# A change to a kernel

A Trainium2 kernel in Tile for eight cores. Each change is traced through the code before it is run; then its result is given, and at the end why.

## The inputs

From the reference program:

~~~python
kernel_name = 'mk_conv_seq_d4_conv_nhwc64_106bd7'
~~~

The reference program's inputs, by name, type and shape, before any split over the cores:

~~~text
x: bfloat16 [4, 64, 64, 64]
L0_conv_Wq: bfloat16 [64, 64]
L0_conv_bq: bfloat16 [64]
L0_conv_Wk: bfloat16 [64, 64]
L0_conv_bk: bfloat16 [64]
L0_conv_Wv: bfloat16 [64, 64]
L0_conv_bv: bfloat16 [64]
L0_conv_gamma: bfloat16 [1]
L1_conv_ln1_g: bfloat16 [64]
L1_conv_ln1_b: bfloat16 [64]
L1_conv_pw1_w: bfloat16 [64, 256]
L1_conv_pw1_b: bfloat16 [256]
L1_conv_dw_w: bfloat16 [3, 3, 1, 256]
L1_conv_dw_b: bfloat16 [256]
L1_conv_sca_w: bfloat16 [128, 128]
L1_conv_sca_b: bfloat16 [128]
L1_conv_pw2_w: bfloat16 [128, 64]
L1_conv_pw2_b: bfloat16 [64]
L1_conv_beta: bfloat16 [1, 1, 1, 64]
L1_conv_ln2_g: bfloat16 [64]
L1_conv_ln2_b: bfloat16 [64]
L1_conv_pw3_w: bfloat16 [64, 256]
L1_conv_pw3_b: bfloat16 [256]
L1_conv_pw4_w: bfloat16 [128, 64]
L1_conv_pw4_b: bfloat16 [64]
L1_conv_gamma: bfloat16 [1, 1, 1, 64]
L3_conv_g_W: bfloat16 [64, 32]
L3_conv_g_b: bfloat16 [32]
L3_conv_phi_W: bfloat16 [64, 32]
L3_conv_phi_b: bfloat16 [32]
L3_conv_theta_W: bfloat16 [64, 32]
L3_conv_theta_b: bfloat16 [32]
L3_conv_w_W: bfloat16 [32, 64]
L3_conv_w_b: bfloat16 [64]
L3_conv_gamma: bfloat16 [64]
L3_conv_beta: bfloat16 [64]
~~~

## The kernel

This version passes the check below. Parts that the changes do not touch are left out, as marked.

~~~python
import numpy as np
import ml_dtypes
import concourse.bass as bass
from concourse import mybir
F32 = mybir.dt.float32
BF = mybir.dt.bfloat16
AF = mybir.ActivationFunctionType
ALU = mybir.AluOpType
# ... lines 9 to 19 stand in the diff
    bf = ml_dtypes.bfloat16
    eye = np.eye(128, dtype=np.float32)
    C = np.eye(64, dtype=np.float32) - 1.0 / 64
    I64 = np.eye(64, dtype=np.float32)
    Z = np.zeros((64, 128), np.float32)
    IC = np.concatenate([I64, C], 1)
    ic = np.zeros((128, 2, 128), np.float32)
    ic[:64, 0] = IC
    ic[64:, 1] = IC
# ... lines 29 to 37 stand in the diff
    mk[7, 64:128, 5] = 0.0
    tap = np.ones((8, 10, 8, 64), np.float32)
# ... lines 40 to 56 left out
def kernel(tc, ins, outs):
    nc = tc.nc
    V, S, P, T = nc.vector, nc.scalar, nc.gpsimd, nc.tensor
# ... lines 60 to 62 left out
    c16_d = nc.inline_tensor(c16, name="c16t")
# ... lines 64 to 67 left out
    with ExitStack() as es:
        cp = es.enter_context(tc.sbuf_pool(name="cp", bufs=1))
        wp = es.enter_context(tc.sbuf_pool(name="wp", bufs=2))
        ep = es.enter_context(tc.sbuf_pool(name="ep", bufs=1))
        pp = es.enter_context(tc.psum_pool(name="pp", bufs=1))
        PID = {nc.sync: nc.sync.partition_id(), S: S.partition_id()}
        ppid = nc.gpsimd.partition_id()
        NE = 8
# ... lines 76 to 82 stand in the diff
            @property
            def t(s):
                return POOLS[s.kind][s.i][:]
            def f(s, *shape):
                a = s.t
                if len(shape) == 1:
                    return a[:, 0:shape[0]]
                n = int(np.prod(shape))
                names = "abcd"[:len(shape)]
                return a[:, 0:n].rearrange("p (%s) -> p %s" % (" ".join(names), " ".join(names)),
                                           **{c: v for c, v in zip(names, shape)})
            def h(s, *shape):
# ... lines 95 to 98 left out
                names = "abcd"[:len(shape)]
                return a[:, 0:n].rearrange("p (%s) -> p %s" % (" ".join(names), " ".join(names)),
                                           **{c: v for c, v in zip(names, shape)})
        class Node:
            pass
        nodes = []
        cur = {"prio": 0}
        def N(eng, cost, fn, deps=(), acq=(), rel=(), prio=None, lat=None, mode="f", at=0.0, cnt=None):
            n = Node()
            n.eng, n.cost, n.fn = eng, cost, fn
# ... lines 109 to 122 stand in the diff
                    w = n.rank + (0.0 if d.eng == n.eng and d.eng in "TS" else d.lat)
                    d.rank = max(getattr(d, "rank", 0.0), w)
            for n in nodes:
                n.prio = -n.rank
            rel_at = []
            eng_t = {}
            succ = {n.idx: [] for n in nodes}
            left = {}
            avail = {}
            for n in nodes:
# ... lines 133 to 142 left out
            order, t, done, pe_mode = [], t0, 0, [None]
            while done < len(nodes):
# ... lines 145 to 148 left out
                for e in cand:
# ... lines 150 to 152 left out
                    for n in cand[e]:
# ... lines 154 to 160 left out
                        key = n.prio
# ... lines 162 to 189 left out
                    order.append(n)
                    done += 1
                    progress = True
                if done == len(nodes):
# ... lines 194 to 196 left out
                assert nxt, "schedule is stuck"
                t = min(nxt)
            return order
# ... lines 200 to 222 stand in the diff
        P.dma_start(out=wqk[:, 1, :], in_=ins["L0_conv_Wk"][:, :])
        S.dma_start(out=idt[:], in_=c16_d[:, 0:128])
        P.dma_start(out=bq[:], in_=ins["L0_conv_bq"][:].unsqueeze(1))
        for hh in range(2):
            P.dma_start(out=wv[64 * hh:64 * hh + 64, :], in_=ins["L0_conv_Wv"][:, :])
        gam0 = ctile("gam0", [128, 1])
# ... lines 229 to 235 stand in the diff
        def ld(name, shape, pieces, eng=None, dt=BF):
            t = K[name] if name in K else ctile(name, shape, dt)
            for o, i in pieces(t):
                if eng is None:
                    N("P", 0.52, lambda o=o, i=i: P.dma_start(out=o, in_=i), prio=3)
                else:
                    eng.dma_start(out=o, in_=i)
            return t
        dww = ins["L1_conv_dw_w"]
        H2 = [slice(0, 64), slice(64, 128)]
# ... lines 246 to 256 left out
        for nm, w in (("mrow", 128), ("taps", 512)):
# ... lines 258 to 264 left out
        ld("scb", [128, 1], lambda t: [(t[:], L1("sca_b")[:].unsqueeze(1))])
# ... lines 266 to 268 left out
        ld("wl3", [128, 3, 32], lambda t: [(t[h, i, :], ins[f"L3_conv_{k}_W"][:, :]) for i, k in enumerate(("theta", "phi", "g")) for h in H2], nc.sync)
        ld("tb", [128, 1], lambda t: [(t[32 * g:32 * g + 32, :], ins["L3_conv_theta_b"][:].unsqueeze(1)) for g in range(4)])
        wwp16 = ctile("wwp16", [34, 64])
        V.memset(wwp16[:], 0.0)
# ... lines 273 to 279 stand in the diff
        xts = [ctile(f"xt{i}", [128, 32, 64]) for i in range(NB)]
        snds = [ctile("snd", [128, 33, 64])] * 2
        XHs = [ctile(f"XH{i}", [128, 9, 66]) for i in range(2)]
        atts = [ctile(f"att{i}", [128, 128]) for i in range(2)]
# ... lines 284 to 289 stand in the diff
        wtp = ctile("wtp", [128, 2, 128])
        wpg = ctile("wpg", [128, 2, 2, 32])
# ... lines 292 to 296 left out
            V.memset(agss[i][:, 128:264].rearrange("p (k f) -> p k f", k=4)[:, :, 32:33], 1.0)
        V.memset(ones[:], 1.0)
# ... lines 299 to 304 stand in the diff
                pt = s1.h(2, 64)
                for i in range(2):
                    T.transpose(pt[0:64, i, :], wqk[:, i, :], idb[0:64, 0:64])
            n = N("T", 0.3, f1, acq=[s1])
            def f2():
                wqkT = ctile("wqkT", [64, 2, 2, 64])
                V.tensor_copy(out=wqkT[:], in_=s1.h(2, 64)[0:64].unsqueeze(2).to_broadcast([64, 2, 2, 64]))
            n = N("V", 0.3, f2, [n], rel=[s1])
# ... lines 313 to 318 left out
            def f4():
                AA = ctile("AA", [128, 128])
                V.tensor_copy(out=AA[:], in_=s2.t[:, 0:128])
                for t in (wv, bv):
                    V.tensor_scalar(out=t[:], in0=t[:], scalar1=K["gam0"][:, 0:1], scalar2=None, op0=ALU.mult)
                bqk = ctile("bqk", [128, 1], F32)
                V.tensor_copy(out=bqk[:], in_=s2.t[:, 128:129])
            return N("V", 0.3, f4, [n], rel=[s2])
        def prep(b, qk, at):
            cur["prio"] = -0.3
            s = Slot("tp")
# ... lines 330 to 336 stand in the diff
                XO[b] = ctile(f"xo{b}", [128, 5, 64])
                V.tensor_copy(out=XO[b][:], in_=s.h(5, 64))
            n = N("V", 0.3, f, [n], rel=[s])
            def f():
                bcast(XT[b][:].rearrange("p (r a) h -> p r (a h)", r=8), XO[b][:, 0:4, :].rearrange("p a h -> p (a h)"))
            cps = [N("P", 0.4, f, [n], lat=2.0)]
            qn = []
            for par in range(2):
                s = Slot("tp")
# ... lines 346 to 370 left out
        def setup():
# ... lines 372 to 429 left out
            def go():
# ... lines 431 to 435 left out
                V.tensor_scalar(out=bm[:], in0=bm[:], scalar1=-1.0 / 64, scalar2=None, op0=ALU.mult)
                bcen = ctile("bcen", [128, 64], F32)
                V.tensor_scalar(out=bcen[:], in0=bf_[:, 0, :], scalar1=bm[:, 0:1], scalar2=None, op0=ALU.add)
                bx2 = ctile("bx2", [128, 64], F32)
                V.tensor_tensor(out=bx2[:], in0=bf_[:, 0, :], in1=bf_[:, 1, :], op=ALU.add)
            out_.append(N("V", 1.0, go, at=AT))
            def go():
                wl3 = g["wl3"]
                for hh in range(2):
# ... lines 445 to 451 stand in the diff
            return out_
        ED, S0, AGR, TH, X4, Y1 = {}, {}, {}, {}, {}, {}
        prev = {"T": None, "S": None}
# ... lines 455 to 461 stand in the diff
                S.activation(eview(), s.t, AF.Exp, **kw())
            m = N("S", cost, f, [n, prev["S"]], rel=[s], prio=0)
            prev["S"] = m
# ... lines 465 to 493 stand in the diff
        AG = [ctile(f"agr{b}", [128, 8, 264]) for b in range(NB)]
        MR = ctile("mr", [64, 8, 34], F32)
        CC = {}
        def open_main():
            CC["es"] = ExitStack()
            outs_ = [t[:] for t in xts + RCV + RM + GR + AG + [MR]]
            CC["cc"] = CC["es"].enter_context(tc.collective(replica_groups=G8, shared_outs=outs_, sems=len(outs_)))
            CC["sems"] = list(CC["cc"].sems)
# ... lines 502 to 508 stand in the diff
            inc = cc.remote_dma_broadcast_einops(dst, src, remote_sem=sem, **(kw or dict(repeat="R p f -> S p R f")))
            cc.wait_inc(sem, inc, acquire=[dst])
        def chain(eng, items, n):
            for c, f in items:
                n = N(eng, c, f, [n])
            return n
        def rsqrt(D, dst, v, n_, tag, n, mask=None):
            def a0():
                D["ri"] = wp.tile([128, n_], mybir.dt.int32, name="ri" + tag, bufs=3)
# ... lines 518 to 522 left out
            items = [(0.075, a0), (0.075, a1)]
# ... lines 524 to 536 left out
        def lnorm(D, s, view, n_, out_name, n, rel, mask=None, bias=None):
# ... lines 538 to 559 left out
        def tr2(D, src, dst, n):
            s = Slot("tp")
            def f():
                pt = s.h(2, 128)
                for p in range(2):
                    T.transpose(pt[:, p, :], D[src][:, 2 * p:2 * p + 2, :].rearrange("p a c -> p (a c)"), idb)
            n = N("T", 0.2, f, [n], acq=[s])
            def g():
# ... lines 568 to 574 stand in the diff
            groups = AVG[b]
            n_vs, first = [None] * 4, [None] * 4
            evs = []
            for gi, g in enumerate(groups):
                gs = slice(g[0], g[-1] + 1)
# ... lines 580 to 586 stand in the diff
                def fr(gs=gs):
                    V.reciprocal(out=D["rs"][:, gs], in_=D["st"][:, gs])
                def fv(gs=gs, ng=ng):
                    V.tensor_tensor(out=D["vs"][:, gs, :], in0=VB[b][:, gs, :], in1=D["rs"][:, gs].unsqueeze(2).to_broadcast([128, ng, 64]), op=ALU.mult)
                n = N("V", 0.09, f, [exp_n[(0, b), 4 * g[-1] + 3], p["v"]])
                nv = chain("V", [(0.09, fr), (0.08 + 0.067 * ng, fv)], n)
                for k in range(4):
                    s = Slot("tp")
                    n = nv if k == 0 else n_last
                    for mt in g:
# ... lines 597 to 603 stand in the diff
                            V.tensor_copy(out=snd[:, 8 * k:8 * k + 8, :], in_=s.f(8, 64))
                            return
                        if gi:
                            V.tensor_tensor(out=snd[:, 8 * k:8 * k + 8, :], in0=s.f(8, 64), in1=snd[:, 8 * k:8 * k + 8, :], op=ALU.add)
# ... lines 608 to 611 left out
                    n = N("V", 0.62, f, [n, first[k]], rel=[s])
                    first[k] = n
            evs = first
            rcv = RCV[b]
            def f():
# ... lines 617 to 623 stand in the diff
                return f
            n = chain("V", [(0.73, tree(4)), (0.4, tree(2)), (0.23, tree(1))], n)
            def f():
                D["x1"] = wp.tile([128, 5, 64], BF, name="x1")
                V.tensor_tensor(out=D["x1"][:].rearrange("p a h -> p (a h)"), in0=rcv[:, 0, :], in1=XO[b][:].rearrange("p a h -> p (a h)"), op=ALU.add)
            n_x1 = n = N("V", 0.23, f, [n])
            s = Slot("tp")
            def f(s=s):
                xc1 = s.f(6, 64)
                for half in range(2):
                    for q in range(3):
                        T.matmul(xc1[H2[half], 2 * q:2 * q + 2, :], D["x1"][:, q + 2 * half, :], cb, start=True, stop=True)
# ... lines 636 to 638 left out
            def f(s=s):
                ptr = s.h(5, 128)
                for j in range(5):
                    T.transpose(ptr[:, j, :], D["xh"][:, j:j + 2, :].rearrange("p a c -> p (a c)"), idb)
            n_tr = n = N("T", 0.3, f, [n], acq=[s])
            XH = XHs[b % 2]
            def f(s=s):
                V.tensor_copy(out=XH[:, 0:4, 1:65], in_=s.h(5, 2, 64)[:, 0:4, 0, :])
            def g(s=s):
                V.tensor_copy(out=XH[:, 4:9, 1:65], in_=s.h(5, 2, 64)[:, 0:5, 1, :])
# ... lines 649 to 655 left out
                def f():
                    T.matmul(so[1].f(8, 64), K["wcL"][0:64, dh, :], XH[0:64, 0:8, dh:dh + 64], start=False, stop=False)
                    T.matmul(so[0].f(8, 64), K["wcL"][64:128, dh, :], XH[64:128, 1:9, dh:dh + 64], start=False, stop=False)
                return f
            def conv(o, w, off, dh):
                def f():
                    T.matmul(so[o].f(8, 64), K[w][:, dh, :], XH[:, off:off + 8, dh:dh + 64], start=False, stop=(dh == 2))
# ... lines 663 to 669 left out
            n1 = n
# ... lines 671 to 673 left out
            def f():
                D["y2s"] = wp.tile([128, 512], BF, name="y2s")
                V.tensor_copy(out=D["y2s"][:], in_=so[1].t)
            n1 = N("V", 0.6, f, [n1], rel=[so[1]])
            def f():
                D["Y"] = wp.tile([128, 512], BF, name="Y")
                D["ysum"] = wp.tile([128, 1], F32, name="ysum")
                V.scalar_tensor_tensor(out=D["Y"][:], in0=so[0].t, scalar=1.0, in1=D["y2s"][:], op0=ALU.mult, op1=ALU.mult, accum_out=D["ysum"][:])
            n = N("V", 0.65, f, [n0, n1], rel=[so[0]])
# ... lines 683 to 689 stand in the diff
                    V.tensor_reduce(out=D["mnb"][:], in_=D["rm"][:].rearrange("p r f -> p (r f)"), axis=AX.X, op=ALU.add)
            n = N("V", 0.1, f, [n])
            sx, sp = Slot("tp"), Slot("tp")
            def f():
                T.matmul(sp.t[:, 0:1], K["scw"][:], D["mnb"][:], start=True, stop=True)
            n = N("T", 0.06, f, [n], acq=[sp, sx])
# ... lines 696 to 705 left out
            def f():
                D["w2s"] = wp.tile([128, 128], BF, name="w2s")
                V.scalar_tensor_tensor(out=D["w2s"][:], in0=K["w2ic"][:], scalar=sp.t[:, 0:1], in1=K["w2b"][:], op0=ALU.mult, op1=ALU.add)
            n = N("V", 0.2, f, [n], rel=[sp])
            def f():
                for w in range(8):
                    T.matmul(sx.f(4, 128)[H2[w // 4], w % 4, :], D["Y"][:, 64 * w:64 * w + 64], D["w2s"][:], start=False, stop=True, skip_group_check=True)
# ... lines 713 to 715 left out
            def f():
                D["x2"] = wp.tile([128, 4, 64], F32, name="x2")
                V.tensor_tensor(out=D["x2"][:], in0=sx.f(4, 128)[:, :, 0:64], in1=K["bx2"][:].unsqueeze(1).to_broadcast([128, 4, 64]), op=ALU.add)
# ... lines 719 to 728 left out
            n1 = N("T", 0.29, pw3(1), [n], acq=[sz[1]])
            n0 = N("T", 0.29, pw3(0), [n1], acq=[sz[0]])
            def f():
                D["z2s"] = wp.tile([128, 512], BF, name="z2s")
                V.tensor_scalar(out=D["z2s"][:], in0=sz[1].t, scalar1=K["b3"][:, 1:2], scalar2=None, op0=ALU.add)
            n1 = N("V", 0.6, f, [n1], rel=[sz[1]])
            def f():
                D["Z"] = wp.tile([128, 512], BF, name="Z")
                V.scalar_tensor_tensor(out=D["Z"][:], in0=sz[0].t, scalar=K["b3"][:, 0:1], in1=D["z2s"][:], op0=ALU.add, op1=ALU.mult)
# ... lines 738 to 746 left out
            def f(s=s):
                D["x3"] = wp.tile([128, 4, 64], BF, name="x3")
                V.tensor_tensor(out=D["x3"][:], in0=s.f(4, 64), in1=D["x2"][:], op=ALU.add)
# ... lines 750 to 759 left out
            n = N("T", 0.25, f, [n], acq=[s])
            def f(s=s):
                D["gs"] = wp.tile([64, 64], F32, name="gs")
                V.tensor_copy(out=D["gs"][:], in_=s.t[0:64, 0:64])
            n = N("V", 0.13, f, [n], rel=[s])
# ... lines 765 to 771 stand in the diff
            def g():
                D["nm"] = wp.tile([64, 1], F32, name="nm")
                V.tensor_reduce(out=D["nm"][:], in_=D["sc"][:], axis=AX.X, op=ALU.max, negate=True)
            n = chain("V", [(0.6, f), (0.13, g)], n)
            def f():
                D["ea"] = wp.tile([64, 64], F32, name="ea")
                D["sa"] = wp.tile([64, 1], F32, name="sa")
                S.activation(D["ea"][:], D["sc"][:], AF.Exp, bias=D["nm"][:, 0:1], accum_out=D["sa"][:])
            n = N("S", 0.35, f, [n], prio=-2)
            def f():
                D["ra"] = wp.tile([64, 1], F32, name="ra")
                V.reciprocal(out=D["ra"][:], in_=D["sa"][:])
            def g():
                D["at"] = wp.tile([64, 2, 64], BF, name="at")
                V.tensor_scalar(out=D["at"][:], in0=D["ea"][:].unsqueeze(1).to_broadcast([64, 2, 64]), scalar1=D["ra"][:, 0:1], scalar2=None, op0=ALU.mult)
            n = chain("V", [(0.075, f), (0.15, g)], n)
            s = Slot("tp")
            def f(s=s):
                T.transpose(s.h(64), D["at"][:].rearrange("p a b -> p (a b)"), idb[0:64, 0:64])
            n = N("T", 0.1, f, [n], acq=[s])
            bd = atts[b % 2]
            def f(s=s):
                for h in H2:
                    V.tensor_copy(out=bd[h, h], in_=s.h(64)[h, :])
            n = N("V", 0.2, f, [n], rel=[s])
            s = Slot("tp")
            def f(s=s):
# ... lines 799 to 805 stand in the diff
            s1, s2 = Slot("tp"), Slot("tp")
            def f():
                xt4 = D["xt4"]
                ppg = s2.t
                for k in range(4):
                    T.matmul(ppg[:, 128 + 32 * k:160 + 32 * k], xt4[:, k % 2, :], wpg[:, k // 2, 1, :], start=True, stop=True, skip_group_check=True)
                for k in range(4):
                    T.matmul(ppg[32 * k:32 * k + 32, 0:128], wpg[:, k // 2, 0, :], xt4[:, k % 2, :], start=True, stop=True, skip_group_check=True)
            n = N("T", 0.5, f, [n], acq=[s2])
            def f():
                for w2 in range(2):
                    T.matmul(s1.t[:, 256 * w2:256 * w2 + 256], wtp[:, w2, :], D["xt4"][:].rearrange("p a b -> p (a b)"), start=True, stop=True, skip_group_check=True)
            n1 = N("T", 0.3, f, [n], acq=[s1])
            def f():
                ags = agss[b % 2]
                ppg = s2.t
                V.tensor_copy(out=ags[:, 0:128], in_=ppg[:, 0:128])
                V.tensor_copy(out=ags[:, 128:264].rearrange("p (k f) -> p k f", k=4)[:, :, 0:32], in_=ppg[:, 128:256].rearrange("p (k f) -> p k f", k=4))
            n = N("V", 0.38, f, [n], rel=[s2])
# ... lines 825 to 836 stand in the diff
            D = {}
            if b in UM:
                sm = Slot("tp")
                for i in range(16):
                    def f(i=i):
# ... lines 842 to 851 stand in the diff
                        V.tensor_copy(out=D["ut"][64 * kk:64 * kk + 34, :], in_=sm.t[64 * kk:64 * kk + 34, :])
# ... lines 853 to 859 stand in the diff
                    def f(i0=i):
                        pn = sn.f(4, 34)
                        for i in range(i0, i0 + UG):
# ... lines 863 to 881 stand in the diff
                for nt in range(4):
                    T.matmul(s.t[0:34, 0:34], D["y1"][:, nt, :], D["y1"][:, nt, :], start=(nt == 0), stop=(nt == 3))
            n = N("T", 0.2, f, [n], acq=[s])
            def f(s=s):
                V.tensor_tensor(out=m2s[0:34, :], in0=s.t[0:34, 0:34], in1=m2s[0:34, :], op=ALU.add)
            n_m = N("V", 0.1, f, [n], rel=[s])
            s = Slot("tp")
            def f(s=s):
                for nt in range(4):
# ... lines 891 to 900 stand in the diff
            wwp, gb = K["wwp16"], K["gb"]
            def f():
# ... lines 903 to 909 stand in the diff
            n = N("V", 0.35, f, [n])
            s = Slot("tp")
            def f(s=s):
                T.matmul(s.t[0:34, 0:64], D["ms"][:], K["wwp"][:], start=True, stop=True)
            n = N("T", 0.3, f, [n], acq=[s])
            def f(s=s):
                D["tt"] = wp.tile([34, 2, 64], F32, name="tt")
                V.tensor_copy(out=D["tt"][:, 0, :], in_=s.t[0:34, 0:64])
                V.tensor_tensor(out=D["tt"][:, 1, :], in0=s.t[0:34, 0:64], in1=K["wwp"][:], op=ALU.mult)
            n = N("V", 0.25, f, [n], rel=[s])
            s = Slot("tp")
            def f(s=s):
                p2_ = s.f(2, 64)[0:34]
                T.matmul(p2_[:, 0, :], K["s34t"][:, 1, :], D["tt"][:, 0, :], start=True, stop=True)
                T.matmul(p2_[:, 1, :], K["s34t"][:, 0, :], D["tt"][:, 1, :], start=True, stop=True)
            n = N("T", 0.4, f, [n], acq=[s])
            def f(s=s):
                p2_ = s.f(2, 64)[0:34]
                st = wp.tile([34, 2, 64], F32, name="stt")
# ... lines 929 to 937 left out
            def f():
                D["sd"] = wp.tile([34, 64], F32, name="sdt")
                S.activation(D["sd"][:], D["vv"][:], AF.Sqrt)
            n = N("S", 1.6, f, [n])
            def f():
                st, sd = D["st"], D["sd"]
# ... lines 944 to 954 left out
            for b in range(NB):
                s = Slot("tp")
                def f(b=b, s=s):
                    pf = s.f(4, 64)
                    for nt in range(4):
                        w = (nt % 2) * 2 + nt // 2
# ... lines 961 to 967 stand in the diff
                    of = RCV[b][:, :, 0:256]
                    bcast(of, D["ob", b][:])
                    for half in range(2):
# ... lines 971 to 1010 stand in the diff
~~~

## The check

Each version is built for the chip and then run in the instruction-level simulator with its race detector on. The run must end, and the outputs must be finite and agree with the reference within bounds. A version can fail by a data race, a semaphore race, a deadlock, NaN or inf, wrong values, a read of memory that it has not written, or a refusal by the build. The simulator fills memory that was never written with NaN and refuses most reads of bytes that still belong to an earlier tile. Tile gives a tile its slot at its first write; tiles of one tag take their slots in the order in which the code first writes them, while other ready work may be reordered; a deadlock over slots is found when the kernel is built.

## Change 1, to the kernel above

~~~diff
--- before.py
+++ after.py
@@ -9,11 +9,11 @@
 AX = mybir.AxisListType
 G8 = [list(range(8))]
 NB = 4
-AVG = [((0, 1), (2, 3))] * 4
+AVG = [((0, 1, 2, 3),)] * 4
 UM = (0, 1, 2)
 UG = 2
 SWP, URG = 2.0, 0.7
-DBG = True
+OKLO, OKHI = 1e-25, 1e25
 def input_shard_spec():
     return {}
 def _consts():
@@ -29,9 +29,11 @@
     cb = np.zeros((128, 128), np.float32)
     cb[:64, :64] = C
     cb[64:, 64:] = C
-    p2 = np.zeros((128, 34), np.float32)
-    p2[0:34, :] = np.eye(34)
-    p2[64:98, :] = np.eye(34)
+    p2 = np.zeros((128, 36), np.float32)
+    p2[0:34, 0:34] = np.eye(34)
+    p2[64:98, 0:34] = np.eye(34)
+    for g in range(4):
+        p2[32 * g:32 * g + 32, 34 + g % 2] = 1.0
     c16 = np.concatenate([eye, ic.reshape(128, 256), cb, p2], 1).astype(bf)
     mk = np.ones((8, 128, 6), np.float32)
     mk[0, 0:64, 0] = 0.0
@@ -76,7 +78,7 @@
         Etiles = [ep.tile([128, 4096], BF, name=f"E{i}") for i in range(NE)]
         EPS = [pp.tile([128, 2, 512], F32, name=f"eps{i}") for i in range(2)]
         TPS = [pp.tile([128, 512], F32, name=f"tp{i}") for i in range(4)]
-        POOLS = {"E": Etiles, "eps": EPS, "tp": TPS}
+        POOLS = {"E": Etiles, "eps": EPS, "tp": TPS, "nm": []}
         class Slot:
             def __init__(s, kind):
                 s.kind, s.i = kind, None
@@ -109,14 +111,15 @@
             n.deps = [d for d in deps if d is not None]
             n.acq, n.rel = list(acq), list(rel)
             n.prio = cur["prio"] if prio is None else prio
-            n.lat = lat if lat is not None else {"V": 0.13, "T": 0.17, "S": 0.17, "P": 0.15, "D": 2.0}[eng]
+            n.lat = lat if lat is not None else {"V": 0.13, "T": 0.2, "S": 0.17, "P": 0.15, "D": 2.0}[eng]
             n.mode, n.at, n.is_exp = mode, at, False
-            n.cnt = cnt if cnt is not None else n.cost * 1950.0
+            n.cnt = cnt if cnt is not None else n.cost * 1365.0
             n.idx = len(nodes)
             nodes.append(n)
             return n
         def list_schedule(t0):
             free = {k: list(range(len(v))) for k, v in POOLS.items()}
+            free["nm"] = [0, 1]
             for n in reversed(nodes):
                 n.rank = getattr(n, "rank", 0.0) + n.cost
                 for d in n.deps:
@@ -200,23 +203,23 @@
         XL, XT, XO, QT, VB = {}, {}, {}, {}, {}
         K = {}
         def load_x(b, engs):
-            t = ctile(f"xl{b}", [64, 10, 64])
+            t = (K[f"xl{b // 2}"] if b % 2 else ctile(f"xl{b // 2}", [128, 10, 64]))[64 * (b % 2):64 * (b % 2) + 64]
             for e, (lo, n, off) in zip(engs, ((1, 8, 0), (0, 1, 63), (9, 1, 8))):
                 pid = PID[e]
                 w0 = pid * 8 if off == 0 else (pid * 8 + off) & 63
                 e.dma_start(out=t[:, lo:lo + n, :], in_=x[b, :, bass.ds(w0, n), :])
             XL[b] = t
         def ctile(name, shape, dt=BF):
-            t = cp.tile(shape, dt, name=name)
-            K[name] = t
-            return t
+            if name not in K:
+                K[name] = cp.tile(shape, dt, name=name)
+            return K[name]
         idt = ctile("idt", [128, 128])
         idb = idt[:]
         wqk = ctile("wqk", [64, 2, 64])
         wv = ctile("wv", [128, 64])
         bq = ctile("bq", [64, 1])
         bv = ctile("bv", [128, 64])
-        cst = ctile("cst", [128, 418])
+        cst = ctile("cst", [128, 420])
         ic, cb = cst[:, 0:256], cst[:, 256:384]
         load_x(0, (nc.sync, S, nc.sync))
         P.dma_start(out=wqk[:, 0, :], in_=ins["L0_conv_Wq"][:, :])
@@ -229,7 +232,7 @@
         P.dma_start(out=gam0[:], in_=_pb(ins["L0_conv_gamma"][:], 128))
         P.dma_start(out=bv[:], in_=_pb(ins["L0_conv_bv"][:], 128))
         load_x(1, (nc.sync,) * 3)
-        nc.sync.dma_start(out=cst[:], in_=c16_d[:, 128:546])
+        nc.sync.dma_start(out=cst[:], in_=c16_d[:, 128:548])
         for b in (2, 3):
             load_x(b, (nc.sync,) * 3)
         pw = {}
@@ -273,7 +276,7 @@
         nc.sync.dma_start(out=wwp16[0:32, :], in_=ins["L3_conv_w_W"][:, :])
         ld("gb", [34, 2, 64], lambda t: [(t[:, 0, :], _pb(ins["L3_conv_gamma"][:], 34)), (t[:, 1, :], _pb(ins["L3_conv_beta"][:], 34))])
         ld("s34t", [34, 2, 34], lambda t: [(t[:], s34_d[:, :, :])], dt=F32)
-        p2f = ctile("p2f", [128, 34], F32)
+        p2f = ctile("p2f", [128, 36], F32)
         wrm = ctile("wrm", [128, 1], F32)
         V.memset(wrm[:], 0.0)
         S.activation(wrm[:], wrm[:], AF.Exp)
@@ -284,6 +287,10 @@
         agss = [ctile(f"ags{i}", [128, 264]) for i in range(2)]
         ones = ctile("ones", [1, 16])
         m2s = ctile("m2s", [64, 34], F32)
+        chk = ctile("chk", [128, 32], F32)
+        ones_f = ctile("ones_f", [128, 1], F32)
+        V.memset(ones_f[:], 1.0)
+        RF = ctile("rf", [128, 8, 1], F32)
         utt = ctile("utt", [128, 512], F32)
         V.memset(utt[:], 0.0)
         w3p = ctile("w3p", [128, 2, 256])
@@ -299,6 +306,7 @@
         for t in (m2s, w3p, wtp, wpg):
             V.memset(t[:], 0.0)
         exp_n = {}
+        SAFE = [False]
         def fold_qk():
             s1, s2 = Slot("tp"), Slot("tp")
             def f1():
@@ -330,7 +338,7 @@
             def f():
                 pt = s.h(5, 64)
                 for j in range(5):
-                    T.transpose(pt[:, j, :], XL[b][:, 2 * j:2 * j + 2, :].rearrange("p a c -> p (a c)"), idb[0:64, 0:64])
+                    T.transpose(pt[:, j, :], XL[b][:, 2 * j:2 * j + 2, :].rearrange("p a c -> p (a c)"), idb[H2[b % 2], H2[b % 2]])
             n = N("T", 0.3, f, acq=[s], at=at)
             def f():
                 XT[b] = xts[b]
@@ -445,7 +453,7 @@
                     hs = H2[hh]
                     V.tensor_copy(out=wtp[hs, hh, :].rearrange("p (g d) -> p g d", g=4), in_=wl3[hs, 0, :].unsqueeze(1).to_broadcast([64, 4, 32]))
                     V.tensor_copy(out=wpg[hs, hh, :, :], in_=wl3[hs, 1:3, :])
-                V.tensor_copy(out=p2f[:], in_=cst[:, 384:418])
+                V.tensor_copy(out=p2f[:], in_=cst[:, 384:420])
                 wwp = ctile("wwp", [34, 64], F32)
                 V.tensor_copy(out=wwp[:], in_=wwp16[:])
             out_.append(N("V", 0.8, go, at=AT))
@@ -455,7 +463,7 @@
         bank = {}
         def exp_chunk(key, i, mm, deps, eslot, eview, kw, cost):
             s = Slot("eps")
-            n = N("T", 0.27, lambda: mm(s.t), [prev["T"]] + deps, acq=[s] + eslot, prio=0, mode=("r", "q")[key[0] // 3], cnt=(512, 256)[key[0] // 3])
+            n = N("T", 0.27, lambda: mm(s.t), [prev["T"]] + deps, acq=[s] + eslot, prio=0, mode="r", cnt=512)
             prev["T"] = n
             n.is_exp = True
             def f():
@@ -465,29 +473,90 @@
             exp_n[key, i] = m
         def l0_exps(b, p):
             ED[b] = [Slot("E") for _ in range(4)]
+            NM = {}
+            def energies(pe, mt, k):
+                for par in range(2):
+                    T.matmul(pe[:, par, :], QT[b][H2[par], mt, :], XT[b][H2[par], 8 * k:8 * k + 8, :], start=True, stop=True)
             for i in range(16):
                 mt, k = i // 4, i % 4
+                deps = ([p["q"][0]] if mt < 2 else [p["q"][1]]) + p["tr"]
+                if SAFE[0] and k == 0:
+                    n = prev["T"]
+                    for q in range(4):
+                        s = Slot("eps")
+                        n = N("T", 0.27, lambda s=s, mt=mt, q=q: energies(s.t, mt, q), [n, prev["S"]] + deps, acq=[s], mode="r")
+                        def f(s=s, mt=mt, q=q):
+                            if mt == 0 and q == 0:
+                                NM["mx"] = wp.tile([128, 4], F32, name="mx0")
+                                NM["nb"] = wp.tile([128, 4], F32, name="nb0")
+                            V.tensor_reduce(out=NM["mx"][:, q:q + 1], in_=s.t.rearrange("p a n -> p (a n)"), axis=AX.X, op=ALU.max)
+                        n = N("V", 1.1, f, [n], rel=[s])
+                    def f(mt=mt):
+                        V.tensor_reduce(out=NM["nb"][:, mt:mt + 1], in_=NM["mx"][:], axis=AX.X, op=ALU.max, negate=True)
+                    nmx = N("V", 0.1, f, [n])
+                if SAFE[0]:
+                    deps = deps + [nmx]
                 def mm(pe, mt=mt, k=k):
                     if mt == 0 and k == 0:
                         S0[b] = wp.tile([128, 4, 4], F32, name="s4")
-                    for par in range(2):
-                        T.matmul(pe[:, par, :], QT[b][H2[par], mt, :], XT[b][H2[par], 8 * k:8 * k + 8, :], start=True, stop=True)
-                deps = ([p["q"][0]] if mt < 2 else [p["q"][1]]) + p["tr"]
+                    energies(pe, mt, k)
                 exp_chunk((0, b), i, mm, deps, [ED[b][mt]] if k == 0 else [],
                           lambda mt=mt, k=k: ED[b][mt].t.rearrange("p (a n) -> p a n", a=2)[:, :, 512 * k:512 * k + 512],
-                          lambda mt=mt, k=k: dict(accum_out=S0[b][:, mt, k:k + 1]), 1.04)
+                          lambda mt=mt, k=k: dict(accum_out=S0[b][:, mt, k:k + 1], **({"bias": NM["nb"][:, mt:mt + 1]} if NM else {})), 1.04)
         EL = {}
+        def l3_max(b, dep, nr):
+            D = {}
+            n = prev["T"]
+            for i in range(16):
+                nt, kp, rh = i // 4, i // 2 % 2, i % 2
+                s = Slot("eps")
+                def f(s=s, nt=nt, kp=kp, rh=rh):
+                    for kk in range(2):
+                        T.matmul(s.t[:, kk, :], TH[b][kp][H2[kk], 128 * nt:128 * nt + 128], AGR[b][H2[kk], 4 * rh:4 * rh + 4, 0:128], start=True, stop=True)
+                n = N("T", 0.27, f, [n, prev["S"]] + dep, acq=[s], mode="r")
+                def f(s=s, i=i, nt=nt):
+                    if i == 0:
+                        D["mx"] = wp.tile([128, 4, 4], F32, name="mx3")
+                    V.tensor_reduce(out=D["mx"][:, nt, i % 4:i % 4 + 1], in_=s.t.rearrange("p a n -> p (a n)"), axis=AX.X, op=ALU.max)
+                n = N("V", 1.1, f, [n], rel=[s])
+            def f():
+                D["nb"] = wp.tile([128, 4], BF, name="nb3")
+                with nc.allow_low_precision("the row maximum rounded to bf16"):
+                    V.tensor_reduce(out=D["nb"][:], in_=D["mx"][:], axis=AX.X, op=ALU.max, negate=True)
+            n = N("V", 0.1, f, [n])
+            s = Slot("tp")
+            def f():
+                for kk in range(2):
+                    for nt in range(4):
+                        T.transpose(s.h(4, 128)[64 * kk:64 * kk + 1, nt, :], D["nb"][:, nt:nt + 1], idb)
+            n = N("T", 0.5, f, [n], acq=[s], mode="c")
+            def f():
+                row = nmrow(nr)
+                for kk in range(2):
+                    V.memset(row[64 * kk:64 * kk + 1, 512:640], 1.0)
+                    V.tensor_copy(out=row[64 * kk:64 * kk + 1, 0:512], in_=s.h(512)[64 * kk:64 * kk + 1, :])
+            return [N("V", 1.5, f, [n], acq=[nr], rel=[s])]
+        def nmrow(nr):
+            return K[f"xl{nr.i}"][:].rearrange("p a c -> p (a c)")
         def l3_exps(b, dep):
             EL[b] = [Slot("E") for _ in range(4)]
+            nr = Slot("nm")
+            if SAFE[0]:
+                dep = dep + l3_max(b, dep, nr)
+            safe = SAFE[0]
             for i in range(16):
                 r, kp = i // 2, i % 2
                 def mm(pe, r=r, kp=kp):
                     for kk in range(2):
-                        ks = slice(32 * (2 * kp + kk), 32 * (2 * kp + kk) + 32)
-                        T.matmul(pe[:, kk, :], AGR[b][ks, r, 0:128], TH[b][ks, :], start=True, stop=True)
+                        T.matmul(pe[:, kk, :], AGR[b][H2[kk], r, 0:128], TH[b][kp][H2[kk], :], start=True, stop=not safe)
+                        if safe:
+                            row = nmrow(nr)[64 * kk:64 * kk + 1, :]
+                            T.matmul(pe[:, kk, :], row[:, 512:640], row[:, 0:512], start=False, stop=True)
                 exp_chunk((3, b), i, mm, dep, [EL[b][i // 4]] if i % 4 == 0 else [],
                           lambda i=i: EL[b][i // 4].t.rearrange("p (q n) -> p q n", q=4)[:, i % 4, :].rearrange("p (a n) -> p a n", a=2),
                           lambda: {}, 0.91)
+            if safe:
+                prev["S"].rel.append(nr)
         RCV = [ctile(f"rcv{b}", [128, 8, 320]) for b in range(NB)]
         RM = [ctile(f"rm{b}", [128, 8, 1], F32) for b in range(NB)]
         GR = [ctile(f"gr{b}", [64, 8, 64], F32) for b in range(NB)]
@@ -502,7 +571,7 @@
         def open_final():
             CC["es"].close()
             CC["es"] = ExitStack()
-            CC["cc"] = CC["es"].enter_context(tc.collective(replica_groups=G8, shared_outs=[t[:, :, 0:256] for t in RCV], sems=NB))
+            CC["cc"] = CC["es"].enter_context(tc.collective(replica_groups=G8, shared_outs=[t[:, :, 0:256] for t in RCV] + [RF[:]], sems=NB + 1))
             CC["sems"] = list(CC["cc"].sems)
         def bcast(dst, src, **kw):
             cc, sem = CC["cc"], CC["sems"].pop(0)
@@ -568,7 +637,7 @@
                 D[dst] = wp.tile([128, 2, 128], BF, name="tro", bufs=3)
                 V.tensor_copy(out=D[dst][:], in_=s.h(2, 128))
             return N("V", 0.2, g, [n], rel=[s])
-        def mid(b, p, setup_nodes):
+        def mid(b, p, setup_nodes, gate):
             cur["prio"] = -1 + 0.1 * b
             D = {}
             snd = snds[b % 2]
@@ -580,7 +649,7 @@
                 ng = len(g)
                 def f(gi=gi, gs=gs):
                     if gi == 0:
-                        D["st"] = wp.tile([128, 4], F32, name="st")
+                        D["st"] = chk[:, 4 * b:4 * b + 4]
                         D["rs"] = wp.tile([128, 4], F32, name="rs")
                         D["vs"] = wp.tile([128, 4, 64], BF, name="vs")
                     V.tensor_reduce(out=D["st"][:, gs], in_=S0[b][:, gs, :], axis=AX.X, op=ALU.add)
@@ -597,7 +666,7 @@
                         def f(k=k, s=s, mt=mt, g=g):
                             for par in range(2):
                                 T.matmul(s.t[H2[par], :], D["vs"][:, mt, :], ED[b][mt].t[:, 2048 * par + 512 * k:2048 * par + 512 * k + 512], start=(mt == g[0]), stop=(mt == g[-1]))
-                        n = N("T", 0.265, f, [n], acq=[s] if mt == g[0] else [], rel=[ED[b][mt]] if k == 3 else [], mode="c", cnt=1024)
+                        n = N("T", 0.265, f, [n], acq=[s] if mt == g[0] else [], rel=[ED[b][mt]] if k == 3 else [], mode="c", cnt=512)
                     n_last = n
                     def f(k=k, s=s, gi=gi):
                         if gi == 0 and len(groups) > 1:
@@ -617,7 +686,7 @@
                 bs = snd[:]
                 ov = bass.AP(bs.tensor, bs.offset, [list(bs.ap[0]), [256, 8], [1, 320]])
                 bcast(rcv[:], ov, rearrange="R p S f -> S p R f")
-            n = N("P", 0.3, f, evs, lat=2.0)
+            n = N("P", 0.3, f, evs, lat=2.35)
             def tree(w):
                 def f():
                     V.tensor_tensor(out=rcv[:, 0:w, :], in0=rcv[:, 0:w, :], in1=rcv[:, w:2 * w, :], op=ALU.add)
@@ -683,7 +752,7 @@
             def f():
                 D["rm"] = RM[b]
                 bcast(RM[b][:], D["ysum"][:])
-            n = N("P", 0.3, f, [n], lat=1.0)
+            n = N("P", 0.3, f, [n], lat=1.3)
             def f():
                 D["mnb"] = wp.tile([128, 1], BF, name="mnb")
                 with nc.allow_low_precision("eight fp32 partial sums to one bf16 matmul operand"):
@@ -765,7 +834,7 @@
             def f():
                 D["gr"] = GR[b]
                 bcast(GR[b][:], D["gs"][:])
-            n = N("P", 0.3, f, [n], lat=1.3)
+            n = N("P", 0.3, f, [n], lat=1.7)
             def f():
                 D["sc"] = wp.tile([64, 64], F32, name="sc")
                 V.tensor_reduce(out=D["sc"][:], in_=D["gr"][:].rearrange("p r f -> p f r"), axis=AX.X, op=ALU.add)
@@ -799,7 +868,7 @@
                 T.matmul(s.f(256), bd[:], D["x3"][:].rearrange("p a b -> p (a b)"), start=True, stop=True)
             n = N("T", 0.17, f, [n], acq=[s])
             def f(s=s):
-                X4[b] = D["x4"] = cp.tile([128, 4, 64], BF, name=f"x4_{b}")
+                X4[b] = D["x4"] = ctile(f"x4_{b}", [128, 4, 64])
                 V.tensor_tensor(out=D["x4"][:], in0=s.f(4, 64), in1=D["x3"][:], op=ALU.add)
             n_x4 = n = N("V", 0.33, f, [n], rel=[s])
             n = tr2(D, "x4", "xt4", n)
@@ -825,12 +894,16 @@
             def f():
                 AGR[b] = AG[b]
                 bcast(AG[b][:], agss[b % 2][:])
-            n = N("P", 0.3, f, [n], lat=1.8)
-            def f():
-                TH[b] = wp.tile([128, 512], BF, name="th")
-                V.tensor_scalar(out=TH[b][:], in0=s1.t, scalar1=K["tb"][:, 0:1], scalar2=None, op0=ALU.add)
-            n1 = N("V", 0.6, f, [n1], rel=[s1])
-            return [n, n1], n_x4
+            n = N("P", 0.3, f, [n], lat=2.25)
+            nth = []
+            TH[b] = {}
+            for v in range(2):
+                def f(v=v):
+                    TH[b][v] = wp.tile([128, 512], BF, name=f"th{v}")
+                    V.tensor_scalar(out=TH[b][v][:], in0=s1.t, scalar1=K["tb"][:, 0:1], scalar2=cst[:, 418 + v:419 + v], op0=ALU.add, op1=ALU.mult)
+                nth.append(N("V", 0.66, f, [n1] + gate, rel=[s1] if v else []))
+                n1 = nth[-1]
+            return [n] + nth, n_x4
         def u3(b):
             cur["prio"] = 6 + 0.1 * b
             sn = Slot("tp")
@@ -842,10 +915,10 @@
                         r, kp = i // 2, i % 2
                         ev = EL[b][i // 4].t.rearrange("p (q n) -> p q n", q=4)[:, i % 4, :].rearrange("p (a n) -> p a n", a=2)
                         for kk in range(2):
-                            k = 2 * kp + kk
+                            k = kp + 2 * kk
                             T.matmul(sm.t[64 * kk:64 * kk + 34, :], AGR[b][:, r, 128 + 34 * k:162 + 34 * k], ev[:, kk, :], start=(i == 0), stop=(i == 15))
                     n = N("T", 0.27, f, [exp_n[(3, b), i]] + ([n] if i else []), acq=[sm] if i == 0 else [],
-                          rel=[EL[b][i // 4]] if i % 4 == 3 else [], mode="c", cnt=1024)
+                          rel=[EL[b][i // 4]] if i % 4 == 3 else [], mode="c", cnt=512)
                 def f():
                     D["ut"] = utt
                     for kk in range(2):
@@ -853,7 +926,7 @@
                 n = N("V", 1.2, f, [n], rel=[sm])
                 def f():
                     for nt in range(4):
-                        T.matmul(sn.f(4, 34)[:, nt, :], D["ut"][:, 128 * nt:128 * nt + 128], K["p2f"][:], start=True, stop=True, skip_group_check=True)
+                        T.matmul(sn.f(4, 34)[:, nt, :], D["ut"][:, 128 * nt:128 * nt + 128], K["p2f"][:, 0:34], start=True, stop=True, skip_group_check=True)
                 n = N("T", 1.0, f, [n], acq=[sn])
             else:
                 for i in range(0, 16, UG):
@@ -863,19 +936,19 @@
                             r, kp = i // 2, i % 2
                             ev = EL[b][i // 4].t.rearrange("p (q n) -> p q n", q=4)[:, i % 4, :].rearrange("p (a n) -> p a n", a=2)
                             for kk in range(2):
-                                k = 2 * kp + kk
+                                k = kp + 2 * kk
                                 for nt in range(4):
                                     T.matmul(pn[:, nt, :], ev[:, kk, 128 * nt:128 * nt + 128], AGR[b][:, r, 128 + 34 * k:162 + 34 * k],
                                              start=(i == 0 and kk == 0 and nt == 0), stop=(i == 15 and kk == 1), skip_group_check=True)
                     n = N("T", 0.28 * UG, f, [exp_n[(3, b), i + UG - 1]] + ([n] if i else []), acq=[sn] if i == 0 else [],
                           rel=[EL[b][i // 4]] if (i + UG) % 4 == 0 else [])
             def f():
-                D["rs"] = wp.tile([128, 4], F32, name="rsu")
-                V.reciprocal(out=D["rs"][:], in_=sn.f(4, 34)[:, :, 32])
+                D["rs"] = chk[:, 16 + 4 * b:20 + 4 * b]
+                V.reciprocal(out=D["rs"], in_=sn.f(4, 34)[:, :, 32])
             def g():
                 D["y1"] = wp.tile([128, 4, 34], BF, name="y1")
-                V.tensor_tensor(out=D["y1"][:], in0=sn.f(4, 34), in1=D["rs"][:].unsqueeze(2).to_broadcast([128, 4, 34]), op=ALU.mult)
-            n = N("V", 0.08, f, [n])
+                V.tensor_tensor(out=D["y1"][:], in0=sn.f(4, 34), in1=D["rs"].unsqueeze(2).to_broadcast([128, 4, 34]), op=ALU.mult)
+            n_r = n = N("V", 0.08, f, [n])
             n_y = n = N("V", 0.23, g, [n], rel=[sn])
             s = Slot("tp")
             def f(s=s):
@@ -891,10 +964,34 @@
                     T.transpose(s.h(4, 128)[0:34, nt, :], D["y1"][:, nt, :], idb)
             n = N("T", 0.35, f, [n_y], acq=[s], prio=cur["prio"] + 0.05)
             def f(s=s):
-                Y1[b] = cp.tile([34, 4, 128], BF, name=f"yt{b}")
+                Y1[b] = ctile(f"yt{b}", [34, 4, 128])
                 V.tensor_copy(out=Y1[b][:], in_=s.h(4, 128)[0:34])
             n = N("V", 0.4, f, [n], rel=[s], prio=cur["prio"] + 0.05)
-            return n_m, n
+            return n_m, n, n_r
+        FLAG = {}
+        def flag(rec_nodes, after):
+            cur["prio"] = 7
+            D = {}
+            def f():
+                D["ge"] = wp.tile([128, 32], F32, name="ckg", bufs=1)
+                V.tensor_scalar(out=D["ge"][:], in0=chk[:], scalar1=OKLO, scalar2=None, op0=ALU.is_ge)
+            def g():
+                D["le"] = wp.tile([128, 32], F32, name="ckl", bufs=1)
+                D["n"] = wp.tile([128, 1], F32, name="ckn", bufs=1)
+                V.scalar_tensor_tensor(out=D["le"][:], in0=chk[:], scalar=OKHI, in1=D["ge"][:], op0=ALU.is_le, op1=ALU.mult, accum_out=D["n"][:])
+            n = N("V", 0.08, f, rec_nodes)
+            n = N("V", 0.1, g, [n])
+            n = N("P", 0.3, lambda: bcast(RF[:], D["n"][:]), [n, after], lat=1.3)
+            def f():
+                D["t"] = wp.tile([128, 1], F32, name="ckt", bufs=1)
+                V.tensor_reduce(out=D["t"][:], in_=RF[:].rearrange("p r f -> p (r f)"), axis=AX.X, op=ALU.add)
+            n = N("V", 0.1, f, [n])
+            s = Slot("tp")
+            n = N("T", 0.1, lambda: T.matmul(s.t[0:1, 0:1], D["t"][:], ones_f[:], start=True, stop=True), [n], acq=[s])
+            def f():
+                FLAG["n"] = ctile("flag", [1, 1], mybir.dt.int32)
+                V.tensor_copy(out=FLAG["n"][:], in_=s.t[0:1, 0:1])
+            N("V", 0.1, f, [n], rel=[s])
         def final(ms_nodes, yt_nodes, x4_nodes):
             cur["prio"] = 8
             D = {}
@@ -903,7 +1000,7 @@
                 D["mr"] = MR
                 bcast(MR[:], m2s[:])
                 open_final()
-            n = N("P", 0.3, f, ms_nodes, lat=1.0)
+            n_b = n = N("P", 0.3, f, ms_nodes, lat=1.0)
             def f():
                 D["ms"] = wp.tile([34, 34], F32, name="ms")
                 V.tensor_reduce(out=D["ms"][:], in_=D["mr"][0:34].rearrange("p r f -> p f r"), axis=AX.X, op=ALU.add)
@@ -961,7 +1058,7 @@
                         T.matmul(pf[:, w, :], Y1[b][:, nt, :], D["wsc"][:], start=True, stop=True, skip_group_check=True)
                 n = N("T", 0.25, f, [n0, yt_nodes[b]], acq=[s])
                 def f(b=b, s=s):
-                    D["ob", b] = cp.tile([128, 256], BF, name=f"ob{b}")
+                    D["ob", b] = ctile(f"ob{b}", [128, 256])
                     V.tensor_tensor(out=D["ob", b][:].rearrange("p (a c) -> p a c", a=4), in0=s.f(4, 64), in1=X4[b][:], op=ALU.add)
                 n = N("V", 0.35, f, [n, x4_nodes[b]], rel=[s])
                 def f(b=b):
@@ -971,40 +1068,40 @@
                         dst = out[b].rearrange("h (r f w) c -> f h r (w c)", r=8, f=2)
                         (nc.sync if half == 0 else nc.scalar).dma_start(out=dst[half], in_=RCV[b][64 * half:64 * half + 64, :, 0:256])
                 n = N("P", 0.3, f, [n], lat=1.6)
+            return n_b
+        def network(pr, su):
+            mids, x4n, un = {}, {}, {}
+            for b in range(NB):
+                l0_exps(b, pr[b])
+            if su is None:
+                su = setup()
+            for b in range(NB):
+                mids[b], x4n[b] = mid(b, pr[b], su, [exp_n[(3, b - 2), 15]] if SAFE[0] and b > 1 else [])
+                l3_exps(b, mids[b])
+                un[b] = u3(b)
+            n = final(*([un[b][i] for b in range(NB)] for i in range(2)), [x4n[b] for b in range(NB)])
+            return [un[b][2] for b in range(NB)], n
+        ENG = {mybir.EngineType.PE, mybir.EngineType.Activation, mybir.EngineType.DVE, mybir.EngineType.Pool}
         cur["prio"] = 0.3
         qk = fold_qk()
-        after = []
-        pr = {}
-        mids = {}
-        x4n = {}
-        su = None
-        for b in range(NB):
-            pr[b] = prep(b, qk, (0.0, 8.0, 11.0, 12.0)[b])
-        for b in range(NB):
-            l0_exps(b, pr[b])
-        su = setup()
-        for b in range(NB):
-            mids[b], x4n[b] = mid(b, pr[b], su)
-        un = {}
-        for b in range(NB):
-            l3_exps(b, mids[b])
-            un[b] = u3(b)
-        final([un[b][0] for b in range(NB)], [un[b][1] for b in range(NB)], [x4n[b] for b in range(NB)])
-        order = list_schedule(3.8)
-        if DBG:
-            for key, n in exp_n.items():
-                if key[1] in (0, 15):
-                    print("EXP", key, round(n.t0, 2))
-            print("END", round(max(n.t0 + n.cost for n in order), 2))
-            for n in order:
-                if n.prio == -1.0:
-                    print("M0", n.eng, n.fn.__code__.co_firstlineno, round(n.rdy, 2), round(n.t0, 2), round(n.t0 - n.rdy, 2))
-            bz = {}
-            for n in order:
-                bz[n.eng] = bz.get(n.eng, 0) + n.cost
-            print(bz)
-        with tc.manual_schedule(engines={mybir.EngineType.PE, mybir.EngineType.Activation, mybir.EngineType.DVE, mybir.EngineType.Pool}):
+        pr = {b: prep(b, qk, (0.0, 8.0, 11.0, 12.0)[b]) for b in range(NB)}
+        flag(*network(pr, None))
+        with tc.manual_schedule(engines=ENG):
             open_main()
-            for n in order:
+            for n in list_schedule(3.8):
                 n.fn()
             CC["es"].close()
+        ok = nc.values_load(FLAG["n"][:], min_val=0, max_val=32768)
+        nodes.clear()
+        exp_n.clear()
+        prev.update(T=None, S=None)
+        SAFE[0] = True
+        with tc.If(ok < 32768):
+            network({b: {"q": [None, None], "v": None, "tr": []} for b in range(NB)}, [])
+            order = list_schedule(0.0)
+            with tc.manual_schedule(engines=ENG):
+                V.memset(m2s[:], 0.0)
+                open_main()
+                for n in order:
+                    n.fn()
+                CC["es"].close()
~~~

### Trace

1. Inventory of the diff.
- `AVG` becomes one group of four; `DBG` is replaced by `OKLO, OKHI`.
- `p2` grows to 36 columns, `cst` to 420, its load to `128:548`, and `p2f` to 36.
- `POOLS` gains `"nm": []`, and latencies and counts in `N` change.
- `xl` tiles are shared by pairs of batches, `ctile` caches, and the transpose identity slice follows `H2[b % 2]`.
- New tiles include `chk`, `ones_f` and `RF`; new flag is `SAFE`.
- `exp_chunk` uses one mode; `l0_exps`, `l3_max`, `nmrow` and `l3_exps` gain a stabilised path.
- `open_final` gains `RF` and one semaphore.
- `mid` writes `D["st"]` into `chk` and makes two masked `TH` tiles; `u3` reindexes `k` and writes `rs` into `chk`.
- `flag`, `network`, `values_load` and a `tc.If` second run are added.

2. Constant columns. `c16` has 128 + 256 + 128 + 36 = 548 columns, and `c16_d[:, 128:548]` is 420 wide. In `cst`, `ic` is 0:256, `cb` is 256:384 and `p2` is 384:420, so columns 418 and 419 are `p2[:, 34]` and `p2[:, 35]`. `K["p2f"][:, 0:34]` keeps the old matmul width. Closed.

3. Shared `xl`. For b=0, `ctile("xl0", [128, 10, 64])` is sliced 0:64; b=1 takes `K["xl0"]` at 64:128; b=2 and 3 do the same with `xl1`. The three DMAs per batch fill rows 1:9, 0 and 9 of its half, so all ten are written. The transpose for b=1 reads partitions 64 to 127 with `idb[64:128, 64:128]`, a true 64x64 identity on the same partitions. Closed.

4. Is the single AV group correct? `g[-1]` is 3, so `fr` waits on `exp_n[(0,b),15]`. `gs` is 0:4, covering `st`, `rs` and `vs`. For k=0, mt=0 starts, mt=3 stops, and `rel=[ED[b][mt]]` occurs at k=3. `gi == 0 and len(groups) > 1` is false, as is `if gi`, so the evacuation lies in the lines after it, which are left out. Slots: batches 0 and 1 take all eight E slots, and batch 2 takes one only after `ED[0][0]` is released at k=3, after the `S0[0]` reduction. The two `s4` buffers therefore survive.

5. Masked L3 operands. `TH[b][v]` is `(s1 + tb) * p2[:, 34 + v]`, nonzero where g % 2 == v. In `mm`, kk=0 and kp=0 contracts partitions 0:64 with only g=0 alive; kk=1 and kp=1 contracts 64:128 with only g=3 alive. The selected group is kp + 2*kk, matching `k = kp + 2 * kk` in both branches of `u3`. Outputs `pe[:, 0, :]` and `pe[:, 1, :]` are in separate banks, so the two 64-row tiles never share a bank. The two pointer scalars are `tb` (default BF) and `cst` (BF); the Trainium skill's Vector engine page requires two such scalars to share a dtype, and they do.

6. `TH` reuse. `th0` and `th1` each have `wp`'s two buffers. Can `TH[2]` be first written before the matmuls that read `TH[0]` are emitted? In the first run the gate is empty. The old `th` also had two buffers with the same exposure. L3 exps of b=0 sit on the long exp chain with high rank, but `exp_n[(3,0)]` needs all 64 L0 exps first, at 1.04 each, so mid(2) could approach them. Whether V then waits across a cycle depends on the omitted scheduler lines and exact times. This remains a risk without a printed failure. In the second run the gate is `[exp_n[(3, b - 2), 15]]`, created before mid(b) because `network` interleaves `mid` and `l3_exps`. That closes the slower run.

7. The flag. `chk` columns 4b to 4b+3 hold L0 sums (0 to 15), and 16+4b to 19+4b hold L3 reciprocals (16 to 31). All 32 are written over 128 partitions before `rec_nodes` complete, since each `n_r` follows its own batch's mid. Per partition the count is at most 32; over eight cores 256; over 128 partitions 32768, exact in fp32. `max_val=32768` and `ok < 32768` agree. Every core sums the same eight counts, so all branch alike. `D["n"]` is [128,1], the same source form as `ysum` into `RM`.

8. Semaphores. `open_main` has 4+4+4+4+4+1 = 21 outputs. The first run uses 21; the second uses 17, since `xts` are not rebroadcast. `open_final` has five: four outputs and `RF`. The flag broadcast depends on `n_b`, whose function calls `open_final`, so its pop comes from the final list. Pop order is the emitted P order, identical on each core. Four leftover semaphores (and one in the second final) have no waits.

9. State for the second run. `nodes`, `exp_n` and `prev` are cleared; indices restart and `p` contains only None, which `N` filters. `m2s`, the one visible accumulator across batches, is zeroed. `x4_`, `yt` and `ob` now use cached `ctile`, so no second persistent allocation is made. `wv` and `bv` scaling sits in `fold_qk`, which is not repeated. `QT` and `VB` are allocated in left-out lines; their lifetime cannot be confirmed.

10. Stabilised L0. `NM` is empty when `SAFE` is false, so no bias is added. When true, `mx` columns 0 to 3 are filled for q=0..3, `nb[:, mt]` is written, and the exps depend on `nmx`. The bias is [128,1] fp32. Each `eps` slot is released by its reduction.

11. Stabilised L3. For i=0, 7 and 15, (nt, kp, rh) is (0,0,0), (1,1,1) and (3,1,1); `mx[:, nt, i % 4]` fills all 16. Transposes write one row at partitions 0 and 64, legal column positions. `nmrow` views 640 bf16 columns of `xl`, whose last reader was `prep`; 0:512 and 512:640 are both written. The added K=1 matmul uses `start=False` after its group's `start=True` in the same bank. Its rows lie in the row tile of that first matmul (0 inside 0:64, 64 inside 64:128), so these are not disjoint row tiles running together. `free["nm"] = [0, 1]` supplies the slots and `prev["S"].rel.append(nr)` returns them after the sixteenth exp.

12. Slots while gated in the second run: mid(2) and mid(3) can each hold one `tp` slot in `s1`, leaving two of four. `l3_max(0)` takes one briefly and `u3(0)` one or two; neither waits on the gated nodes. No cycle appears.

13. Space. `xl` falls from four 1280-byte tiles to two. The second `th` tag adds 2 KiB per partition, and the rest are small. No sum is needed.

14. Weighing. No printed line yields a certain fault. The riskiest new accesses are the ungated `TH[2]` write in the first run and the reuse of persistent tiles and collectives inside `tc.If`. Of the latter, the reuse of persistent tiles is covered in the printed code by `ctile` caching and the `m2s` memset; the former rests on exp-chain ranking rather than a dependency. The forecast is a pass, with a slot deadlock the main alternative.

Verdict before the run: it passes the check (chance of passing: 69 in 100).

### Result

The version passed the check.

## Why change 1 passed

A near version deadlocked:

~~~text
concourse.bass_interp.DeadlockException: Deadlock detected!
Tile th0_3225 (needed by I-3226, InstTensorScalarPtr from kernel.py::903) is waiting for a slot of tag 'th0' (without tag= or offset=, a tile's tag is its name) of pool 'wp' (bufs=2); all of that tag's slots are held by th0_2590, th0_2910.
If the tiles on a line above must be live at the same time, raise bufs= for their tag or give some of them another tag.
Core 0, ins I-3229, InstTensorReduce from kernel.py::520 deadlocked waiting for instruction I-3226, InstTensorScalarPtr from kernel.py::903 to start in instruction I-3229
[cut]
~~~

From that version to this one:

~~~diff
--- before.py
+++ after.py
@@ -638,5 +638,5 @@
                 V.tensor_copy(out=D[dst][:], in_=s.h(2, 128))
             return N("V", 0.2, g, [n], rel=[s])
-        def mid(b, p, setup_nodes):
+        def mid(b, p, setup_nodes, gate):
             cur["prio"] = -1 + 0.1 * b
             D = {}
@@ -902,5 +902,5 @@
                     TH[b][v] = wp.tile([128, 512], BF, name=f"th{v}")
                     V.tensor_scalar(out=TH[b][v][:], in0=s1.t, scalar1=K["tb"][:, 0:1], scalar2=cst[:, 418 + v:419 + v], op0=ALU.add, op1=ALU.mult)
-                nth.append(N("V", 0.66, f, [n1], rel=[s1] if v else []))
+                nth.append(N("V", 0.66, f, [n1] + gate, rel=[s1] if v else []))
                 n1 = nth[-1]
             return [n] + nth, n_x4
@@ -1077,6 +1077,5 @@
                 su = setup()
             for b in range(NB):
-                mids[b], x4n[b] = mid(b, pr[b], su)
-            for b in range(NB):
+                mids[b], x4n[b] = mid(b, pr[b], su, [exp_n[(3, b - 2), 15]] if SAFE[0] and b > 1 else [])
                 l3_exps(b, mids[b])
                 un[b] = u3(b)
~~~

The easiest place to break is the second network inside `tc.If`. Tags `th0` and `th1` each have two `wp` slots, and batch 2 needs a third `th0`. That slot frees only when the matmuls reading batch 0's `TH` are done. With `SAFE[0]` true those readers include `l3_max`, whose energies pass through `V.tensor_reduce` before the exponentials can start. If V's fixed order puts the third `TH` write before those reductions, V waits for a slot that only its own later work can free.

The near version did that. It had no gate and created all the mids before any L3 stage. Its message has `th0_3225`, needed by I-3226, waiting while `th0_2590` and `th0_2910` hold both slots. I-3229, an InstTensorReduce, waits for I-3226 to start. Counted from the hunk header of change 1, line 520 is the `V.tensor_reduce` of `l3_max`, which is built only when `SAFE[0]` is true, and the repair shifts no line above 638. The message does not name the batches; the holders are likely the `TH` tiles of two earlier batches.

Here `[exp_n[(3, b - 2), 15]] if SAFE[0] and b > 1 else []` enters the deps through `[n1] + gate`. The interleaved loop makes that node exist before `mid(b)` asks for it. All reads of the tile two batches back are therefore ordered ahead of the new write. The rule, a slot granted at first write and held until its readers finish, comes from the message and Tile's slot rule, with V's order set by the code.

On a chip. No chip run of this version is shown, and a pass in the simulator leaves that open.

The trace in hindsight. The forecast was right, and step 6 decided it by naming the gate and the interleaving that makes its node available. It stopped short of the mechanism: it did not say that `l3_max` puts V reductions among the work that frees the slot. Step 14 then ranked the ungated first run and the `tc.If` reuse as riskiest, not the second run's `TH` slots. The result settles step 6's doubt about the ungated first run for this schedule, and it agrees with step 12's finding of no cycle over `tp` slots. Steps 4, 6 and 9 touched left-out lines: the evacuation, the scheduler body, and the lifetime of `QT` and `VB`.

To carry over. When a fallback pass adds work on an in-order engine between a rotating tile's write and its last read, check that the write that needs the next free slot depends on the end of those reads, and that the node it depends on has already been created.
